# ALiBi attention, output gated by a top-4 mixture-of-experts feed-forward

A Trainium2 kernel in raw Bass, and a series of changes to it. Each change is traced through the code, then its result is given.

The kernel walks 32 (batch, head) units; every engine runs its own `phase(it, k)` through `phases`, a `Fori` over groups of four units with peeled phases at both ends. In phase k the tensor engine computes `pass1` scores of unit k + 2 for row maxima and sums, normalised transposed `pass2` scores of unit k, and `values` of unit k - 1, with one expert and a share of the shared expert interleaved two units ahead. Scores use PSUM banks 0 to 4, head outputs bank 5, and the expert work alternates between banks 6 and 7. The scalar engine takes exponentials and tanh, the vector engine maxima, clamps and gating, and gpsimd the normaliser chain, gathers and scatters. Explicit semaphores with counts per unit order the engines, and the last phases gate the projected attention by the expert sum and add the input.

## The inputs

The reference program's inputs, by name, type and shape:

~~~text
L0_attn_qkv: float32 [2, 1024, 256]
L0_attn_in_proj: float32 [768, 256]
L0_attn_in_proj_bias: float32 [768]
L0_attn_out_w: float32 [256, 256]
L0_attn_out_b: float32 [256]
L0_attn_alibi_slopes: float32 [16]
L0_ffn_w_norm: float32 [256]
L0_ffn_w_router: float32 [256, 32]
L0_ffn_w_gate: float32 [32, 256, 176]
L0_ffn_w_up: float32 [32, 256, 176]
L0_ffn_w_down: float32 [32, 176, 256]
L0_ffn_sw_gate: float32 [256, 704]
L0_ffn_sw_up: float32 [256, 704]
L0_ffn_sw_down: float32 [704, 256]
L0_ffn_w_shared_gate: float32 [256, 1]
~~~

## The kernel

This version passes the check below. Parts that the changes do not touch are left out, as marked.

~~~python
from contextlib import ExitStack
import concourse.bass as bass
from concourse import mybir
F32 = mybir.dt.float32
F32R = mybir.dt.float32r
BF16 = mybir.dt.bfloat16
I32 = mybir.dt.int32
U32 = mybir.dt.uint32
ALU = mybir.AluOpType
ACT = mybir.ActivationFunctionType
AX_X = mybir.AxisListType.X
P = 128
B, S, D = 2, 1024, 256
T = B * S
NT = T // P
NQ = S // P
KC = D // P
H = 16
DH = D // H
E, TOPK, F, CAP = 32, 4, 176, 128
FE = F // 2
FS = 704
NF = -(-FS // P)
FSZ = [min(P, FS - P * c) for c in range(NF)]
SCALE = float(DH) ** -0.5
FLOOR = 1e-10
MASK = -1e30
LN_SLOPE = -0.6931471805599453 / (1 << 23)
LN_BASE = 0.6931471805599453 * (127 - 0.0430)
LN_EPS, RMS_EPS = 1e-5, 1e-6
UNITS = B * H
SLOTS = 4
SPLIT_ROWS = 6 * DH
SHIFT = SPLIT_ROWS
ROWS = SHIFT + 3 + 12
BLK = 256
BROWS = 65
O_BANK, AUX = 5, 6
TR, SA, GU, SB, DN = range(5)
AUX_TASKS = 5
C_COL = 256
W0, XN0, R0, XF0, QK0, POS0, QK1, V0, U0 = 0, 4, 12, 14, 22, 26, 31, 39, 47
PRO_TASKS = 48
def qk_task(b, j):
    return QK1 + j if b else QK0 + j + (j >= 4)
def step_tile(s):
    return NQ - 1 - s
AHEAD = 2 * NQ
P1_BANK = [0, 2, 0, 2, 0, 1, 0, 2]
P2_BANK = [4, 4, 4, 4, 3, 3, 3, 3]
P2_LATE = [4, 0, 4, 0, 3, 0, 3, 0]
def prob_offset(s):
    return s * (s + 1) // 2 * P
VALUE_BATCH = (range(0, 7), range(7, 8))
LEAD = 2
PROJECT_BANK = [2, 6, 7, 2, 6, 7, 2, 3]
DIRECT = UNITS - NQ
def value_order(batch):
    queues = {c: [(s, c) for s in VALUE_BATCH[batch] if step_tile(s) <= NQ - 1 - c] for c in range(4)}
    filled = {c: 0 for c in queues}
    order = []
    while any(queues.values()):
        c = min((c for c in queues if queues[c]), key=lambda c: (filled[c], -c))
        s, _ = queues[c].pop(0)
        filled[c] += 2 if c >= step_tile(s) else 1
        order.append((s, c))
    return order
def build(nc, x, in_proj, in_b, out_w, out_b, slopes, w_norm, w_router, w_gate, w_up, w_down,
          sw_gate, sw_up, sw_down, w_sg, out):
    ctx = ExitStack()
    with ctx:
        def sb(name, shape, dt=F32):
            return ctx.enter_context(nc.sbuf_tensor(name, shape, dt))
        def sem(name):
            return ctx.enter_context(nc.semaphore(name))
        def dram(name, shape, dt=F32):
            return nc.dram_tensor(name, shape, dt, kind="Internal").ap()
# ... lines 78 to 84 left out
        XN = sb("XN", [P, NT, D])
        STACKS = sb("STACKS", [P, 2 * SLOTS, S], BF16)
        stf = STACKS[:, :, :].rearrange("p a s -> p (a s)").bitcast(F32)
        XF = stf.rearrange("p (t d) -> p t d", d=D)
        XNT = sb("XNT", [P, KC, T])
        XFT = sb("XFT", [P, KC, T])
        SH = XNT[:, :, :].rearrange("p a (t d) -> p (a t) d", d=D)
        ATTS = XN[:, :, :].rearrange("p t d -> p (t d)").rearrange("p (a b s) -> p a b s", b=B, a=KC)
        PROJ = [stf[:, 512 * n:512 * (n + 1)] for n in (0, 1, 4, 5)]
        VS = sb("VS", [P, UNITS, NQ * DH])
        PB = sb("PB", [P, 2, 36 * P])
        pbf = PB[:, :, :].rearrange("p a n -> p (a n)")
        OH = pbf[:, 0:1024].bitcast(BF16).rearrange("p (t k e) -> p t k e", t=NT, k=TOPK)
        PROD = pbf[:, 3072:4096].bitcast(BF16).rearrange("p (t k e) -> p t k e", t=NT, k=TOPK)
        IDS = pbf[:, 1024:3072].bitcast(BF16).rearrange("p (t k w e) -> p t k w e", t=NT, k=TOPK, w=2)
        INW = pbf[:, 0:1536].rearrange("p (a d) -> p a d", a=6)
        OW = pbf[:, 1536:2048].rearrange("p (a d) -> p a d", a=2)
        XAGAIN = SH[:, 0:NQ, :].rearrange("p t d -> p (t d)")
        QS = [STACKS[:, r, :] for r in range(SLOTS)]
        KS = [STACKS[:, SLOTS + r, :] for r in range(SLOTS)]
        WGU = [sb(f"WGU{r}", [P, KC, 2 * F]) for r in range(SLOTS)]
        STAGE = [[WGU[r][:, a, :] for r in range(SLOTS)] for a in range(2)]
        WDS = sb("WDS", [P, SLOTS, 2, D])
        WD = [WDS[0:FE, r] for r in range(SLOTS)]
        PLACE = WDS[:, :, :, :].rearrange("p r a d -> p (r a d)").bitcast(BF16)\
            .rearrange("p (h n c) -> p h n c", h=2, c=CAP)
        MOE = XFT[:, :, :].rearrange("p c n -> p (c n)")
        TANH = [WDS[:, :, :, :].rearrange("p r a d -> p (r a d)")[:, 512 * n:512 * (n + 1)] for n in range(4)]
        TANH += [VS[:, :, :].rearrange("p u n -> p (u n)")[:, 512 * n:512 * (n + 1)] for n in range(4, 8)]
        SWGH = sb("SWGH", [P, KC, FS], F32R)
        SWUH = sb("SWUH", [P, KC, FS], F32R)
        SWGL = sb("SWGL", [P, KC, FS], F32R)
        SWUL = sb("SWUL", [P, KC, FS], F32R)
        SWD = sb("SWD", [P, NF, D])
        WIT = sb("WIT", [P, KC, 3 * D])
        OWT = sb("OWT", [P, KC, D])
        RW = sb("RW", [P, KC, E + 1])
        B3 = sb("B3", [BROWS, 2 * D], BF16)
        BQK = sb("BQK", [P, 6])
        BQS = sb("BQS", [P, 6])
        IDF = sb("IDF", [P, P])
        IDB = sb("IDB", [P, P], BF16)
        MQ = sb("MQ", [P, P], BF16)
        MK = sb("MK", [P, P], BF16)
        LT = sb("LT", [P, P], BF16)
        ONEB = sb("ONEB", [P, P], BF16)
        SL = sb("SL", [H, 1])
        SLR = sb("SLR", [H, 2])
        SLB = sb("SLB", [H, 3], BF16)
        SLP = sb("SLP", [H, 3])
        vsb = VS[0:H, :, :].rearrange("p u n -> p (u n)").bitcast(BF16).rearrange("p (a s) -> p a s", s=S)
        SROW, IROW, ONER = vsb[:, 0:3, :], vsb[:, 3:7, :], vsb[:, 7, :]
        BNS = sb("BNS", [P, NT, 6])
        MV = sb("MV", [P, NT, 2])
        WNC = sb("WNC", [P, KC])
        ET = sb("ET", [P, 2, BLK])
        NRM = sb("NRM", [P, 6, NT])
# ... lines 142 to 145 left out
        LE = pbf[:, 8448:8960].rearrange("p (t e) -> p t e", e=E)
        ZS = sb("ZS", [P, NT])
        ZR = sb("ZR", [P, NT])
        SGE = sb("SGE", [P, NT])
        SG = sb("SG", [P, NT])
        IO32 = sb("IO32", [P, E])
        IDXF = sb("IDXF", [P, NT, TOPK])
        PK = sb("PK", [P, NT, TOPK])
        IOC = sb("IOC", [P, CAP], BF16)
        IOP = sb("IOP", [P, 2])
        TOK = sb("TOK", [P, E])
        DUMP = sb("DUMP", [P, E])
        TABS = sb("TABS", [P, E * 2], I32)
        TS = sb("TS", [P, KC, B])
        VSUM = sb("VSUM", [P, KC, B])
        UL = sb("UL", [P, UNITS])
        NEGM = sb("NEGM", [P, 2, NQ])
        LSUM = sb("LSUM", [P, 2, NQ])
        LNS = sb("LNS", [P, NQ])
        LEX = sb("LEX", [P, NQ])
        CC = sb("CC", [P, NQ])
        CR = sb("CR", [P, 2, NQ])
        C3 = sb("C3", [P, 3, NQ], BF16)
        CT = sb("CT", [3 * NQ, P], BF16)
        VH = sb("VH", [P, 2, NQ, 2 * DH])
        OEV = sb("OEV", [P, SLOTS, 2, P])
        SEL = OEV[:, :, :, :].rearrange("p r t q -> p (r t q)").rearrange("p (k c d) -> p k c d", k=8, c=4)
        XES = sb("XES", [P, 2 * (D + E) + KC * P])
        XE = XES[:, 0:2 * (D + E)].rearrange("p (r d) -> p r d", r=2)
        XET = XES[:, 2 * (D + E):].rearrange("p (c m) -> p c m", c=KC)
        IDX = sb("IDX", [P, SLOTS, 2], I32)
        RT = sb("RT", [P, BLK])
        HE = sb("HE", [FE, 2, CAP])
        HN = sb("HN", [CAP, F])
        HS = sb("HS", [P, NF, BLK])
        YE = sb("YE", [P, 2, D])
        BR = YE[0:1, :, :].rearrange("p a d -> p (a d)")
        BREST = VH[0:1, :, :, :].rearrange("p a t d -> p (a t d)")
        BPART = HE[0:1, :, :].rearrange("p a n -> p (a n)").bitcast(BF16)
        ZROW = HS[0:H, 0:2, :].rearrange("p a n -> p (a n)").bitcast(BF16)
        hsf = HS[:, :, :].rearrange("p a n -> p (a n)")
        WN = hsf[:, 512:512 + D]
        LG = hsf[:, 768:768 + NT * (E + 1)].rearrange("p (t e) -> p t e", e=E + 1)
        MB = RT[:, :].bitcast(BF16).rearrange("p (t e) -> p t e", e=E)
        QV = [pbf[:, o:o + 512] for o in (4096, 4608, 5120)] + [ET[:, :, :].rearrange("p a n -> p (a n)")]
        SPL = [t.bitcast(BF16).rearrange("p (a t) -> p a t", a=3)
               for t in (*(pbf[:, o:o + 768] for o in (5632, 6400, 7168)), XES[:, 0:768])]
        RING = len(SPL)
        XFH = sb("XFH", [P, KC, BLK], F32R)
        XFL = sb("XFL", [P, KC, BLK], F32R)
        SGB = sb("SGB", [P, 2])
        PSB = ctx.enter_context(nc.psum_tensor("PSB", [P, 8, 512], F32))
# ... lines 198 to 240 left out
        p1_ready = sem("p1_ready")
        max_ready = sem("max_ready")
        exp1_done = sem("exp1_done")
        p2_ready = sem("p2_ready")
        exp2_done = sem("exp2_done")
        clamp_done = sem("clamp_done")
        pv_done = sem("pv_done")
        v_ready = sem("v_ready")
        o_evacuated = sem("o_evacuated")
        o_stored = [sem(f"o_stored{r}") for r in range(SLOTS)]
        seed_ready = sem("seed_ready")
        seed_exp = sem("seed_exp")
        c_chain = sem("c_chain")
        c_parts_ready = sem("c_parts_ready")
        c_flipped = sem("c_flipped")
        c_turned = sem("c_turned")
        c_rows_ready = sem("c_rows_ready")
        aux_ready = [sem(f"aux_ready{b}") for b in range(2)]
        shared_out = sem("shared_out")
        tanh_ready = sem("tanh_ready")
# ... lines 261 to 280 left out
        fin_early = sem("fin_early")
        last_rows = [sem(f"last_rows{c}") for c in range(4)]
        fin_z = sem("fin_z")
        fin_e = sem("fin_e")
        fin_out = sem("fin_out")
        stored = sem("stored")
        added_out = sem("added_out")
        def bank(n):
            return PSB[:, n % 8, :]
        class Link:
            def __init__(self, eng, semaphore):
                self.eng, self.semaphore, self.n = eng, semaphore, 0
            def __call__(self, ins):
# ... lines 294 to 299 left out
        def products_of(n):
            return bank(n).rearrange("p (a h d) -> p a h d", a=2, d=DH)
# ... lines 302 to 304 left out
        def unit(it, k, per=1, add=0):
            return it * (SLOTS * per) + (per * k + add)
        def turn(it, k, n, per=1, add=0):
            return it * (SLOTS // n * per) + (per * (k // n) + add)
        def aux(it, k, a):
            n = AUX_TASKS * k + a
            return n % 2, it * (SLOTS * AUX_TASKS // 2) + n // 2
        def silu_index(k, task):
            return 10 * (k // SLOTS) + 3 * (k % SLOTS) + (0 if k % SLOTS == 3 else {SA: 0, GU: 1, SB: 2}[task])
        def silu(it, k, task):
            return it * 10 + silu_index(k, task)
        def aux_done(it, k, task):
# ... lines 317 to 324 left out
            return silu_done, silu(it, k, task) + 1
        def phases(eng, phase, first=2, turns=UNITS // SLOTS - 1):
            for k in range(-LEAD, first):
                phase(0, k)
            with eng.Fori(0, turns) as it:
                for k in range(first, first + SLOTS):
                    phase(it, k)
            for k in range(first + SLOTS * turns, UNITS + 1):
                phase(0, k)
        def exists(it, k):
            return not isinstance(it, int) or 0 <= k < UNITS
# ... lines 336 to 339 left out
        def _(sp):
# ... lines 341 to 378 left out
            sp.dma_start(moe_rows[0:T].rearrange("(t p) d -> p t d", p=P), XN[:, :, :]).then_inc(moe_started, 16)
            sp.dma_start(moe_rows[T:T + CAP], XN[:, 0, :]).then_inc(moe_started, 16)
            sp.wait_ge(xf_ready, NT)
            rows_t = xf_rows.rearrange("(t p) d -> p t d", p=P)
# ... lines 383 to 396 left out
            for n in range(XF0, XF0 + 8):
                sp.wait_ge(pro_free[n % 8], n // 8 + 1)
            def load_operand(t, rows, plan, alibi, u_head, u, semaphore):
                one = rows[:, bass.ds(u_head, DH), :]
                for r, part in enumerate(plan):
# ... lines 402 to 418 left out
            for r in range(RING):
                sp.wait_ge(split_stored[r], 16 * len(range(r, 8, RING)))
            store_parts(8)
            load_queries(0, 0, 0)
# ... lines 423 to 436 left out
            for r in range(RING):
                sp.wait_ge(split_stored[r], 16 * len(range(r, 16, RING)))
            def phase(it, k):
                if k >= 1 and exists(it, k + 3):
                    hold(sp, p2_ready, unit(it, k, NQ))
                    load_stack(unit(it, k, DH, 3 * DH), unit(it, k, 1, 3), (k + 3) % SLOTS)
                w = k + LEAD
                if exists(it, w - 1) and exists(it, w + 3):
                    bank_, before = aux(it, w - 1, DN)
                    hold(sp, aux_ready[bank_], before + 1)
                    load_expert(unit(it, w, 1, 3), (w + 3) % SLOTS)
                if isinstance(it, int) and k == UNITS - 1:
                    load_experts_sum()
                if exists(it, k - 1):
                    store_heads(it, k - 1)
                if exists(it, k + 1):
                    store_shift(it, k + 1)
                if isinstance(it, int) and k == DIRECT + 1:
                    load_again(0)
                if isinstance(it, int) and k == DIRECT + 2:
                    load_again(1)
            def store_shift(it, k):
                hold(sp, c_turned, unit(it, k, 1, 1))
                rows = QS[k % SLOTS]
                for a in range(3):
                    sp.dma_start(rows[SHIFT + a:SHIFT + a + 1, :].rearrange("o (t q) -> o t q", q=P),
                                 CT[NQ * a:NQ * a + NQ, :]).then_inc(c_rows_ready, 16)
            def store_heads(it, k):
                hold(sp, o_evacuated, unit(it, k, 1, 1))
# ... lines 466 to 501 left out
            out_t = out.rearrange("b (t p) d -> p (b t) d", p=P)
            late = XAGAIN.rearrange("p (t d) -> p t d", d=D)
            for g in range(NT // 4, NT // 2):
                t = 2 * g - NQ
                sp.wait_ge(fin_out, g - NT // 4 + 1)
                sp.dma_start(out_t[:, 2 * g:2 * g + 2, :], late[:, t:t + 2, :]).then_inc(stored, 16)
            sp.wait_ge(stored, 16 * (NT // 4))
            sp.wait_ge(added_out, 16 * (NT // 4))
            sp.wait_ge(x_again[0], 16)
        @block.tensor
        def _(pe):
            def begin(n):
                if n >= 8:
                    pe.wait_ge(pro_free[n % 8], n // 8)
                return bank(n)
# ... lines 517 to 582 left out
            qk(1)
            def add_bias(o, first):
                return pe.matmul(o.rearrange("p (a d) -> p a d", a=2), ONEB[0:BROWS, :],
                                 B3[:, first:first + D].unsqueeze(1).broadcast_to([BROWS, 2, D]),
# ... lines 587 to 610 left out
            for b in range(8):
                pe.wait_ge(pro_free[b], PRO_TASKS // 8)
            def pass1(it, k, s):
                i = step_tile(s)
                slot = k % SLOTS
                base = P1_BANK[s] * 512
                if s == 0:
                    pe.wait_ge(stack_loaded[slot], turn(it, k, SLOTS, 14 * 16, 14 * 16))
                used = {0: -1, 1: 0, 2: 1, 3: 2, 4: 3, 5: 3, 6: 5, 7: 4}[s]
                if k > 0 or used > 0:
                    pe.wait_ge(exp1_done, unit(it, k, NQ, used))
                if k >= 2 and s == 1:
                    pe.wait_ge(exp2_done, unit(it, k, NQ, -2 * NQ))
                w = P * (i + 1)
                q = QS[slot][0:ROWS, i * P:(i + 1) * P]
                pe.matmul(psf[:, base + i * P:base + w], IDB[:, :], MQ[:, :],
                          start=True, stop=False, skip_group_check=True)
                for c0 in reversed(range(0, w, 512)):
                    c1 = min(c0 + 512, w)
                    ins = pe.matmul(psf[:, base + c0:base + c1], q, KS[slot][0:ROWS, c0:c1],
                                    start=(c1 < w), stop=True, skip_group_check=True)
                ins.then_inc(p1_ready, 1)
            def pass2(it, k, s, ahead):
                j = step_tile(s)
                slot = k % SLOTS
                base = (P2_BANK if ahead else P2_LATE)[s] * 512
                if s == 0:
                    pe.wait_ge(c_rows_ready, unit(it, k, 48, 48))
                if s == 4 and ahead:
                    pe.wait_ge(exp1_done, unit(it, k, NQ, AHEAD + 4))
                if ahead or (s == 0 and not is_last(it, k)):
                    pe.wait_ge(exp2_done, unit(it, k, NQ, s))
                else:
                    pe.wait_ge(exp1_done, UNITS * NQ)
                    pe.wait_ge(exp2_done, unit(it, k, NQ, s - 1))
                w = P * (NQ - j)
                key = KS[slot][0:ROWS, j * P:(j + 1) * P]
                pe.matmul(psf[:, base:base + P], IDB[:, :], MK[:, :],
                          start=True, stop=False, skip_group_check=True)
                for c0 in reversed(range(0, w, 512)):
                    c1 = min(c0 + 512, w)
                    ins = pe.matmul(psf[:, base + c0:base + c1], key, QS[slot][0:ROWS, j * P + c0:j * P + c1],
                                    start=(c0 > 0), stop=True, skip_group_check=True)
                ins.then_inc(p2_ready, 1)
            def values(it, k, batch):
                par = k % 2
                if batch == 0:
                    pe.wait_ge(o_evacuated, unit(it, k))
                    pe.wait_ge(v_ready, unit(it, k, 1, 1))
                    pe.wait_ge(c_turned, unit(it, k, 1, 2) if exists(it, k + 1) else UNITS)
                pe.wait_ge(clamp_done, unit(it, k, NQ, VALUE_BATCH[batch][-1] + 1))
                for s, c in value_order(batch):
                    j, far = step_tile(s), NQ - 1 - c
                    probs = PB[:, par, prob_offset(s):prob_offset(s) + (s + 1) * P].rearrange("p (t q) -> p t q", q=P)
                    o = PSB[32 * c:32 * c + 32, O_BANK, 0:2 * P].rearrange("p (t q) -> p t q", q=P)
                    v = VH[:, par, j, :]
                    if c >= j:
                        ins = pe.matmul(o, v, probs[:, c - j:far - j + 1:far - c, :],
                                        start=False, stop=(j == 0), skip_group_check=True)
                    else:
                        ins = pe.matmul(o[:, 1, :], v, probs[:, far - j, :],
                                        start=(far == j), stop=False, skip_group_check=True)
                ins.then_inc(pv_done, 1)
# ... lines 674 to 680 left out
            def c_transpose(it, k):
                pe.wait_ge(c_parts_ready, unit(it, k, 1, 1))
                if k >= 2:
                    pe.wait_ge(c_turned, unit(it, k))
                    pe.wait_ge(o_evacuated, unit(it, k, 1, -1))
                pe.transpose(PSB[0:3 * NQ, O_BANK, C_COL:C_COL + P // 2].bitcast(BF16),
                             C3[:, :, :].rearrange("p a t -> p (a t)"), IDB[:, :]).then_inc(c_flipped, 1)
# ... lines 688 to 692 left out
            def expert_up(it, k, part):
                slot = k % SLOTS
                b, _ = aux(it, k, GU)
                o, ready = PSB[:, AUX + b, :], aux_ready[b]
                if part == 0:
                    aux_begin(it, k, GU)
                    pe.wait_ge(expert_loaded[slot], turn(it, k, SLOTS, 48, 48))
                    pe.wait_ge(xet_ready, unit(it, k, 1, 1))
                ins = pe.matmul(o[:, 0:2 * F], XET[:, part, :], WGU[slot][:, part, :],
                                start=(part == 0), stop=(part == KC - 1))
                if part:
                    ins.then_inc(ready, 1)
            def hidden_transpose(it, k):
                b, _ = aux(it, k, GU)
                o = PSB[:, AUX + b, :]
                pe.wait_ge(silu_done, silu(it, k, GU) + 1)
                for f in range(2):
                    ins = pe.transpose(o[0:FE, f * P:(f + 1) * P], HN[:, f * FE:(f + 1) * FE], IDF[:, :])
                ins.then_inc(he_flipped, 1)
# ... lines 712 to 717 left out
            def shared(it, k, task, part):
                slot, which = k % SLOTS, 0 if task == SA else 1
                b, _ = aux(it, k, task)
                o, ready = PSB[:, AUX + b, :], aux_ready[b]
                if part == 0:
                    aux_begin(it, k, task)
                if slot < 3:
                    ch = 2 * slot + which
                    m = FSZ[ch]
                    if k == 0 and ch == 0 and part == 0:
                        pe.wait_ge(sw_loaded, 16 * 10)
                        pe.wait_ge(sw_split, 2 * SLOTS)
                    if ch == 0 and part == 0:
                        pe.wait_ge(block_ready, turn(it, k, SLOTS, 2, 2))
                    high, left = (SWUH, SWUL) if part else (SWGH, SWGL)
                    for c in range(KC):
                        for w, v in ((high, XFH), (high, XFL), (left, XFH)):
                            ins = pe.matmul(o[0:m, part * BLK:(part + 1) * BLK], w[:, c, ch * P:ch * P + m],
                                            v[:, c, :], start=(c == 0 and v is XFH and w is high),
                                            stop=(c == KC - 1 and w is left))
                else:
                    if which == 0 and part == 0:
                        pe.wait_ge(silu_done, silu(it, k, GU))
                    for ch in range(3 * part, 3 * part + 3):
                        m = FSZ[ch]
                        ins = pe.matmul(o[:, 0:D], HS[0:m, ch, which * P:(which + 1) * P], SWD[0:m, ch, :],
                                        start=(ch == 0), stop=(ch == NF - 1))
                if part:
                    ins.then_inc(ready, 1)
# ... lines 747 to 776 left out
                for c in (min(t, NQ - 1 - t), min(t + 1, NQ - 2 - t)):
                    pe.wait_ge(last_rows[c], 16)
                project_part(g, 1).then_inc(fin_mm, 1)
            def phase(it, k):
                w = k + LEAD
                for s in range(NQ):
                    if exists(it, k + 2):
                        pass1(it, k + 2, s)
                    if exists(it, k):
                        pass2(it, k, s, exists(it, k + 2))
                    if s == 0 and exists(it, k - 1):
                        values(it, k - 1, 0)
                    if s == 1 and exists(it, w - 1):
                        expert_down(it, w - 1, *aux_begin(it, w - 1, DN))
                    if s == 1 and exists(it, w):
                        expert_transpose(it, w, *aux_begin(it, w, TR))
                    if s == 2 and exists(it, k - 1):
                        values(it, k - 1, 1)
                    if s in (2, 3) and exists(it, w):
                        shared(it, w, SA, s - 2)
                    if s in (4, 5) and exists(it, w):
                        expert_up(it, w, s - 4)
                    if s == 5 and exists(it, k + 1):
                        c_transpose(it, k + 1)
                    if s == 7 and exists(it, w):
                        hidden_transpose(it, w)
                    if s in (6, 7) and exists(it, w):
                        shared(it, w, SB, s - 6)
                    if isinstance(it, int) and k == UNITS - 2 and s >= NQ - 4:
                        project(s - (NQ - 4))
                    if is_last(it, k) and s in (3, 5, 7):
                        project((s + 5) // 2)
# ... lines 809 to 813 left out
        def _(act):
# ... lines 815 to 817 left out
            def evacuate(n, dst, src):
                act.activation(dst, src, ACT.Copy).then_inc(pro_free[n % 8], 1)
            act.wait_ge(stat_ready, 1)
            act.activation(NRM[:, 1, :], NRM[:, 0, :], ACT.Sqrt).then_inc(sqrt_ready, 1)
# ... lines 822 to 837 left out
            def router_exponentials():
                act.wait_ge(router_shifted, 1)
                act.activation(LE[:, :, :], LS0[:, :, :], ACT.Exp).then_inc(router_exp, 1)
                act.activation(SGE[:, :], LG[:, :, E], ACT.Tanh, scale=0.5).then_inc(router_exp, 1)
            def second_part(i):
                act.wait_ge(rest_ready, i + 1)
                act.activation(SPL[i % RING][:, 1, :], QV[i % RING], ACT.Copy).then_inc(second_ready, 1)
            def qk(b):
                for j in range(8):
# ... lines 847 to 849 left out
                    if i >= RING:
                        act.wait_ge(split_ready, i - RING + 1)
                        act.wait_ge(split_stored[i % RING], 16 * (i // RING))
                    act.activation(QV[i % RING], o, ACT.Identity, bias=BQS[:, m:m + 1], scale=scale).then_inc(qv_ready, 1)
                    act.activation(SPL[i % RING][:, 0, :], o, ACT.Identity, bias=BQS[:, m:m + 1], scale=scale)\
                        .then_inc(pro_free[n % 8], 1)
# ... lines 856 to 871 left out
            act.activation(UL[:, :].rearrange("p (b m h) -> p h m b", b=B, m=KC),
                           o[:, 64:64 + 32].rearrange("p (h m b) -> p h m b", h=8, b=B), ACT.Copy)\
                .then_inc(pro_free[U0 % 8], 1)
            def exp1(it, k, s):
                i, par = step_tile(s), k % 2
                base = P1_BANK[s] * 512
                sc = psf[:, base:base + (i + 1) * P]
                act.wait_ge(max_ready, unit(it, k, NQ, s + 1))
                if s == 0 and k >= 2:
                    act.wait_ge(c_parts_ready, unit(it, k, 1, -1))
                act.activation(sc, sc, ACT.Exp, bias=NEGM[:, par, i:i + 1],
                               accum_out=LSUM[:, par, i:i + 1]).then_inc(exp1_done, 1)
            def exp2(it, k, s, ahead):
                base = (P2_BANK if ahead else P2_LATE)[s] * 512
                if s == 0 and k >= 2:
                    act.wait_ge(pv_done, unit(it, k, 2, -2))
                act.wait_ge(p2_ready, unit(it, k, NQ, s + 1))
                act.activation(PB[:, k % 2, prob_offset(s):prob_offset(s) + (s + 1) * P],
                               psf[:, base:base + (s + 1) * P], ACT.Exp).then_inc(exp2_done, 1)
            def exp_seed(it, k):
                act.wait_ge(seed_ready, unit(it, k, 1, 1))
                act.activation(LEX[:, :], LNS[:, :], ACT.Exp).then_inc(seed_exp, 1)
            def aux_task(it, k, a):
                b, before = aux(it, k, a)
                act.wait_ge(aux_ready[b], before + 1)
                return PSB[:, AUX + b, :]
            def tanh_gate(it, k, task_, rows, cols=BLK):
                z = silu_index(k, task_)
                o = aux_task(it, k, task_)
                if z >= 2:
                    act.wait_ge(silu_done, silu(it, k, task_) - 1)
                act.activation(ET[0:rows, z % 2, 0:cols], o[0:rows, 0:cols], ACT.Tanh, scale=0.5)\
                    .then_inc(tanh_ready, 1)
            def shared(it, k, task_):
                which = 0 if task_ == SA else 1
                slot = k % SLOTS
                if slot < 3:
                    tanh_gate(it, k, task_, FSZ[2 * slot + which])
                else:
                    o = aux_task(it, k, task_)
                    t = turn(it, k, SLOTS, 2, which)
                    act.wait_ge(scale_ready, turn(it, k, SLOTS, 1, 1))
                    dst = SH[:, t, :] if isinstance(t, int) else SH[:, bass.ds(t, 1), :].rearrange("p o d -> p (o d)")
                    act.activation(dst, o[:, 0:D], ACT.Copy, scale=SGB[:, which:which + 1]).then_inc(shared_out, 1)
            def weigh(it, k):
                o = aux_task(it, k, DN)
                act.wait_ge(idx_ready, unit(it, k, 1, 1))
                if k >= 1:
                    act.wait_ge(ye_free, unit(it, k))
                act.activation(YE[:, k % 2, :], o[:, 0:D], ACT.Copy,
                               scale=XE[:, k % 2, bass.ds(unit(it, k, 1, D), 1)]).then_inc(ye_ready, 1)
            def projected(g):
                act.wait_ge(fin_mm, g + 1)
                act.activation(PROJ[g], PSB[:, PROJECT_BANK[g], :], ACT.Copy, scale=0.5).then_inc(part_out, 1)
            def tanh_sum(g):
                c = slice(512 * g, 512 * (g + 1))
                if g < NT // 2 - 1:
                    act.wait_ge(moe_loaded[g], 16)
                else:
                    act.wait_ge(fin_z, 1)
                if g == NT // 4:
                    act.wait_ge(v_ready, UNITS)
                act.activation(TANH[g], MOE[:, c], ACT.Tanh, scale=0.5).then_inc(fin_e, 1)
            def phase(it, k):
                w = k + LEAD
                for s in range(NQ):
                    if s == 0 and exists(it, w - 1):
                        shared(it, w - 1, SB)
                    if s == 2 and exists(it, w):
                        o = aux_task(it, w, TR)
                        act.activation(XET[:, :, :].rearrange("p c m -> p (c m)"), o[:, 0:D], ACT.Copy)\
                            .then_inc(xet_ready, 1)
                    if s == 4 and exists(it, w):
                        shared(it, w, SA)
                    if s == 6 and exists(it, w):
                        tanh_gate(it, w, GU, CAP, F)
                    if exists(it, k):
                        exp2(it, k, s, exists(it, k + 2))
                    if s == 0 and isinstance(it, int) and k == UNITS - 2:
                        exp_seed(it, k + 1)
                    if s == 1 and exists(it, w - 1):
                        weigh(it, w - 1)
                    if s == 1 and exists(it, k + 1) and not (isinstance(it, int) and k == UNITS - 2):
                        exp_seed(it, k + 1)
                    if exists(it, k + 2):
                        exp1(it, k + 2, s)
                    if isinstance(it, int) and k == UNITS - 2 and s >= NQ - 3:
                        projected(s - (NQ - 3))
                    if isinstance(it, int) and k == UNITS - 1 and s == 0:
                        projected(3)
                    if isinstance(it, int) and k == UNITS - 1:
                        for g in ((0,), (), (1,), (2,), (), (3,), (4,), (5, 6))[s]:
                            tanh_sum(g)
            phases(act, phase)
            tanh_sum(NT // 2 - 1)
            act.wait_ge(o_evacuated, UNITS)
            d0 = (UNITS - 1 - DIRECT) * DH
            rows = ATTS[d0:d0 + DH, 1, 1, :].rearrange("d (t q) -> d t q", q=P)
            for c in (1, 3):
                act.dma_start(rows[:, c:NQ - c:NQ - 1 - 2 * c, :], OEV[32 * c:32 * c + DH, (UNITS - 1) % SLOTS, :, :])\
                    .then_inc(last_rows[c], 16)
        @block.vector
        def _(dve):
# ... lines 975 to 1124 left out
                dve.tensor_reduce(NEGM[:, par, i:i + 1], psf[:, base:base + (i + 1) * P], AX_X, ALU.max,
                                  negate=True).then_inc(max_ready, 1)
            def clamp(it, k, s):
                dve.wait_ge(exp2_done, unit(it, k, NQ, s + 1))
                p = PB[:, k % 2, prob_offset(s):prob_offset(s) + (s + 1) * P]
                dve.tensor_scalar(p, p, FLOOR, 0.0, ALU.subtract, ALU.max).then_inc(clamp_done, 1)
            def turn_shift(it, k):
                dve.wait_ge(c_flipped, unit(it, k, 1, 1))
                if k >= 1:
                    dve.wait_ge(c_rows_ready, unit(it, k, 48))
                dve.tensor_copy(CT[:, :], PSB[0:3 * NQ, O_BANK, C_COL:C_COL + P // 2].bitcast(BF16))\
                    .then_inc(c_turned, 1)
            def silu_up(it, k, task_, dst, rows, cols=BLK):
                b, _ = aux(it, k, task_)
                z = silu_index(k, task_)
                n = silu(it, k, task_)
                psum = PSB[0:rows, AUX + b, :]
                if not (isinstance(n, int) and n == 0):
                    dve.wait_ge(silu_done, n)
                dve.wait_ge(tanh_ready, n + 1)
                dve.scalar_tensor_tensor(out=RT[0:rows, 0:cols], in0=ET[0:rows, z % 2, 0:cols], scalar=1.0,
                                         in1=psum[:, 0:cols], op0=ALU.add, op1=ALU.mult).then_inc(silu_chain, 1)
                dve.wait_ge(silu_chain, n + 1)
                dve.scalar_tensor_tensor(out=dst, in0=RT[0:rows, 0:cols], scalar=0.5, in1=psum[:, cols:2 * cols],
                                         op0=ALU.mult, op1=ALU.mult).then_inc(silu_done, 1)
            def shared(it, k, task_):
                slot = k % SLOTS
                if slot == 3:
                    return
                ch = 2 * slot + (0 if task_ == SA else 1)
                if ch == 0 and k >= SLOTS:
                    b, before = aux(it, k - 1, SB)
                    dve.wait_ge(aux_ready[b], before + 1)
                silu_up(it, k, task_, HS[0:FSZ[ch], ch, :], FSZ[ch])
            def hidden_turned(it, k):
                b, _ = aux(it, k, GU)
                dve.wait_ge(he_flipped, unit(it, k, 1, 1))
                if exists(it, k - 1):
                    down, before = aux(it, k - 1, DN)
                    dve.wait_ge(aux_ready[down], before + 1)
                dve.tensor_copy(HE[:, :, :].rearrange("p f c -> p (f c)"), PSB[0:FE, AUX + b, 0:2 * P]).then_inc(he_ready, 1)
            def evacuate_heads(it, k):
                slot = k % SLOTS
                dve.wait_ge(pv_done, unit(it, k, 2, 2))
                dve.wait_ge(o_stored[slot], turn(it, k, SLOTS, 64, 64))
                u = unit(it, k)
                ul = UL[:, u:u + 1] if isinstance(u, int) else UL[:, bass.ds(u, 1)]
                dve.tensor_scalar(OEV[:, slot, :, :], PSB[:, O_BANK, 0:2 * P].rearrange("p (t q) -> p t q", q=P),
                                  ul, None, ALU.add).then_inc(o_evacuated, 1)
            dve.wait_ge(pro_free[U0 % 8], U0 // 8 + 1)
            def gate(g):
                c = slice(512 * g, 512 * (g + 1))
                dve.wait_ge(fin_e, g + 1)
                dve.scalar_tensor_tensor(out=MOE[:, c], in0=TANH[g], scalar=1.0, in1=MOE[:, c],
                                         op0=ALU.add, op1=ALU.mult).then_inc(fin_gate, 1)
            def last_sum():
                c = slice(512 * (NT // 2 - 1), 512 * (NT // 2))
                dve.wait_ge(moe_loaded[NT // 2 - 1], 16)
                dve.tensor_tensor(MOE[:, c], MOE[:, c], SH.rearrange("p t d -> p (t d)")[:, c], ALU.add).then_inc(fin_z, 1)
            def early_product(g):
                dve.wait_ge(part_out, g + 1)
                dve.wait_ge(fin_gate, g + 1)
                dve.tensor_tensor(TANH[g], PROJ[g], MOE[:, 512 * g:512 * (g + 1)], ALU.mult).then_inc(fin_early, 1)
            def product(g):
                c = slice(512 * g, 512 * (g + 1))
                dve.wait_ge(fin_mm, g + 1)
                dve.wait_ge(fin_gate, g + 1)
                dve.scalar_tensor_tensor(out=TANH[g], in0=PSB[:, PROJECT_BANK[g], :], scalar=0.5, in1=MOE[:, c],
                                         op0=ALU.mult, op1=ALU.mult).then_inc(fin_product, 1)
            def add_input(g):
                n = g - NT // 4
                x_late = XAGAIN[:, 512 * n:512 * (n + 1)]
                dve.wait_ge(x_again[1], 16)
                dve.wait_ge(fin_product, n + 1)
                dve.tensor_tensor(x_late, x_late, TANH[g], ALU.add).then_inc(fin_out, 1)
            def phase(it, k):
                w = k + LEAD
                for s in range(NQ):
                    if isinstance(it, int) and k == UNITS and s == 1:
                        for g in (4, 5):
                            gate(g)
                    if s > 0 and exists(it, k):
                        clamp(it, k, s - 1)
                    if exists(it, k + 2):
                        row_max(it, k + 2, s)
                    if s == 0 and exists(it, w - 1):
                        shared(it, w - 1, SB)
                    if s == 0 and exists(it, k - 1):
                        clamp(it, k - 1, NQ - 1)
                    if s == 3 and exists(it, k - 1):
                        evacuate_heads(it, k - 1)
                    if isinstance(it, int) and k == UNITS - 1 and s >= 3:
                        if s == 4:
                            last_sum()
                        else:
                            gate((0, 0, 1, 2, 3)[s - 3])
                    if s == 4 and exists(it, w):
                        shared(it, w, SA)
                    if s == 5 and exists(it, k + 1):
                        turn_shift(it, k + 1)
                    if s == 6 and exists(it, w):
                        if w >= 1:
                            dve.wait_ge(he_flipped, unit(it, w))
                        silu_up(it, w, GU, HN[:, :], CAP, F)
                    if s == 7 and exists(it, w):
                        hidden_turned(it, w)
            phases(dve, phase)
            for g in range(6, NT // 2):
                gate(g)
            for g in range(NT // 4):
                early_product(g)
            for g in range(NT // 4, NT // 2):
                product(g)
                add_input(g)
        @block.gpsimd
        def _(pool):
            link = Link(pool, pool_self)
# ... lines 1242 to 1363 left out
            def add_shared(it, k):
# ... lines 1365 to 1367 left out
                rows = moe_rows[bass.ds(turn(it, k, SLOTS, BLK, -BLK), BLK), :].rearrange("(t p) d -> p t d", p=P)
                pool.dma_start(rows, tiles, accum_op=ALU.add).then_inc(shared_added, 16)
            def scatter(it, k):
                slot, par = k % SLOTS, k % 2
# ... lines 1372 to 1387 left out
            def phase(it, k):
                w = k + LEAD
                if exists(it, k + 1):
                    chain(it, k + 1)
                if exists(it, w - 1):
                    scatter(it, w - 1)
                if exists(it, k + 1):
                    prepare_values(it, k + 1)
                if exists(it, w + 1):
                    gather(it, w + 1)
                if exists(it, w) and w % SLOTS == 0:
                    copy_scales(it, w)
                    if w >= SLOTS:
                        add_shared(it, w)
                if exists(it, w) and w % SLOTS == SLOTS - 1 and exists(it, w + 1):
                    b, before = aux(it, w - 1, SB)
                    hold(pool, aux_ready[b], before + 1)
                    copy_block(it, w + 1)
            phases(pool, phase, 1)
            pool.wait_ge(x_again[0], 16)
            out_t = out.rearrange("b (t p) d -> p (b t) d", p=P)
            for g in range(NT // 4):
                pool.wait_ge(fin_early, g + 1)
                pool.dma_start(out_t[:, 2 * g:2 * g + 2, :], TANH[g].rearrange("p (t d) -> p t d", d=D), accum_op=ALU.add)\
                    .then_inc(added_out, 16)
_INS = ['L0_attn_qkv', 'L0_attn_in_proj', 'L0_attn_in_proj_bias', 'L0_attn_out_w', 'L0_attn_out_b',
        'L0_attn_alibi_slopes', 'L0_ffn_w_norm', 'L0_ffn_w_router', 'L0_ffn_w_gate', 'L0_ffn_w_up',
        'L0_ffn_w_down', 'L0_ffn_sw_gate', 'L0_ffn_sw_up', 'L0_ffn_sw_down', 'L0_ffn_w_shared_gate']
def kernel(**inputs):
    import numpy as _np
    import concourse.bacc as _bacc
# ... lines 1419 to 1422 left out
    for name in _INS:
        a = _np.ascontiguousarray(inputs[name])
        arrays[f"in_{name}_dram"] = a
        args.append(nc.dram_tensor(f"in_{name}_dram", a.shape, _mybir.dt.from_np(a.dtype), kind="ExternalInput").ap())
    args.append(nc.dram_tensor("out_0_dram", (B, S, D), _mybir.dt.float32, kind="ExternalOutput").ap())
# ... lines 1428 to 1431 left out
~~~

## The check

Each version is built for the chip and then run in the instruction-level simulator with its race detector on. The run must end, and the outputs must be finite and agree with the reference within bounds. A version can fail by a data race (a PSUM bank conflict among them), a semaphore race, a deadlock, NaN or inf, wrong values, a read of memory that it has not written, or a refusal by the build. The simulator fills memory that was never written with NaN and refuses most reads of bytes that still belong to an earlier tile.

## Change 1, to the kernel above

~~~diff
--- before.py
+++ after.py
@@ -937,10 +937,6 @@
                 for s in range(NQ):
                     if s == 0 and exists(it, w - 1):
                         shared(it, w - 1, SB)
-                    if s == 2 and exists(it, w):
-                        o = aux_task(it, w, TR)
-                        act.activation(XET[:, :, :].rearrange("p c m -> p (c m)"), o[:, 0:D], ACT.Copy)\
-                            .then_inc(xet_ready, 1)
                     if s == 4 and exists(it, w):
                         shared(it, w, SA)
                     if s == 6 and exists(it, w):
@@ -1128,6 +1124,10 @@
                 dve.wait_ge(exp2_done, unit(it, k, NQ, s + 1))
                 p = PB[:, k % 2, prob_offset(s):prob_offset(s) + (s + 1) * P]
                 dve.tensor_scalar(p, p, FLOOR, 0.0, ALU.subtract, ALU.max).then_inc(clamp_done, 1)
+            def turn_rows(it, k):
+                b, before = aux(it, k, TR)
+                dve.wait_ge(aux_ready[b], before + 1)
+                dve.tensor_copy(XET[:, :, :].rearrange("p c m -> p (c m)"), PSB[:, AUX + b, 0:D]).then_inc(xet_ready, 1)
             def turn_shift(it, k):
                 dve.wait_ge(c_flipped, unit(it, k, 1, 1))
                 if k >= 1:
@@ -1201,8 +1201,8 @@
                 w = k + LEAD
                 for s in range(NQ):
                     if isinstance(it, int) and k == UNITS and s == 1:
-                        for g in (4, 5):
-                            gate(g)
+                        for g in range(2):
+                            early_product(g)
                     if s > 0 and exists(it, k):
                         clamp(it, k, s - 1)
                     if exists(it, k + 2):
@@ -1211,6 +1211,8 @@
                         shared(it, w - 1, SB)
                     if s == 0 and exists(it, k - 1):
                         clamp(it, k - 1, NQ - 1)
+                    if s == 2 and exists(it, w):
+                        turn_rows(it, w)
                     if s == 3 and exists(it, k - 1):
                         evacuate_heads(it, k - 1)
                     if isinstance(it, int) and k == UNITS - 1 and s >= 3:
~~~

The change moves the copy into `XET` from the scalar engine to a vector-engine function `turn_rows`, and replaces `gate(4)` and `gate(5)` in the last phase with `early_product(0)` and `early_product(1)`. Two things are to be checked: whether `XET` is no longer read by `expert_up` when `turn_rows` rewrites it, and whether each group is gated and multiplied exactly once, with `fin_gate` reaching every awaited count.

`expert_up` reads `XET` at steps 4 and 5, and its second part raises `aux_ready`. `tanh_gate` waits for that at step 6, and `silu_up` for `GU` waits for `tanh_ready` on the vector queue. `turn_rows` for the next expert stands at step 2 of the following phase, so the read is over.

At `k == UNITS - 1` gates 0 to 3 run; at `k == UNITS` `early_product(0)` writes `TANH[0]`, a view of `WDS`, and raises `fin_early` to 1. gpsimd then starts the DMA that reads `TANH[0]`. The tail still runs `gate(6)`, `gate(7)` and `for g in range(NT // 4): early_product(g)`. The second `early_product(0)` rewrites `TANH[0]` after waiting only for `part_out` and `fin_gate`; `added_out` is awaited on the sync engine alone. The write races the DMA's read.

The bytes rewritten are the same, but a chip would still hang: `gate(4)` and `gate(5)` are gone, `fin_gate` stops at 6, and `product(6)` waits for 7. That wait stands behind the racing write.

Verdict: it fails with a data race.

Result: the version failed with a data race.

~~~text
RaceCondition: Single-core race (core 0)
WRITE(WDS) without proper synchronization with prior op READ(WDS) that updates added_out to 16, but this WRITE only waited on added_out >= 0. The prior op is SDMA packets on SWDGE queue 0 (qPoolDynamic) engines 0,1,2,3,4,5,6,7,8,9,10,11,12,13,14,15 (#71 on engine 0).
Prior Instruction I-5146 :  PL DMACopy wait:S[fin_early]>=1 out=[dt.float32@out_0_dram_set:[[256, 128], [32768, 2], [1, 256]]] in=[dt.float32@WDS_set:[[2048, 128], [256, 2], [1, 256]]] queue=qPoolDynamic mode=Copy oob_is_err=True cce_op=AluOpType.add single_packet=False ant_dge_precooked=False  update:S[added_out]+=16
[cut]
~~~

## Change 2, to the kernel above

~~~diff
--- before.py
+++ after.py
@@ -50,11 +50,20 @@
 P2_BANK = [4, 4, 4, 4, 3, 3, 3, 3]
 P2_LATE = [4, 0, 4, 0, 3, 0, 3, 0]
 def prob_offset(s):
-    return s * (s + 1) // 2 * P
+    return 9 * P * s if s < NQ // 2 else P * (10 * (NQ - 1 - s) + 1)
+def diagonal(probs, tiles):
+    n = len(tiles)
+    if tiles.start < NQ // 2:
+        first, step, at = prob_offset(tiles.start), 9 * P, 0
+    else:
+        first, step, at = prob_offset(tiles[-1]) - 9 * P, 10 * P, 9 * P
+    return probs[:, first:first + step * n].rearrange("p (n c) -> p n c", c=step)[:, :, at:at + P]
+FILLED = (range(0, 4), range(4, 7))
 VALUE_BATCH = (range(0, 7), range(7, 8))
 LEAD = 2
 PROJECT_BANK = [2, 6, 7, 2, 6, 7, 2, 3]
 DIRECT = UNITS - NQ
+AGAIN = range(DIRECT + 1, DIRECT + 6)
 def value_order(batch):
     queues = {c: [(s, c) for s in VALUE_BATCH[batch] if step_tile(s) <= NQ - 1 - c] for c in range(4)}
     filled = {c: 0 for c in queues}
@@ -244,6 +253,7 @@
         p2_ready = sem("p2_ready")
         exp2_done = sem("exp2_done")
         clamp_done = sem("clamp_done")
+        fill_done = sem("fill_done")
         pv_done = sem("pv_done")
         v_ready = sem("v_ready")
         o_evacuated = sem("o_evacuated")
~~~

The change gives `prob_offset` a new formula for placing the probability blocks in `PB`, and adds `diagonal`, `FILLED`, `AGAIN` and the semaphore `fill_done`. Two things are to be checked: whether the eight blocks of `(s + 1) * P` columns stay disjoint and within `36 * P`, and whether the earlier views of `PB`, such as `SPL` and `LE`, are finished with before `exp2` writes their bytes in the new order.

In units of P columns, steps 0 to 3 start at 0, 9, 18 and 27, and steps 4 to 7 at 31, 21, 11 and 1. With s + 1 units each, the blocks in address order are step 0 [0, 1), 7 [1, 9), 1 [9, 11), 6 [11, 18), 2 [18, 21), 5 [21, 27), 3 [27, 31) and 4 [31, 36). They tile 36 exactly. `exp2`, `clamp` and `values` all address through `prob_offset`, and for `k >= 2` step 0 waits for `pv_done` at 2k - 2, which frees the whole half.

Unit 0's first `exp2` needs `pass2(it, 0, 0)`, which waits for `c_rows_ready` at 48. The sync engine issues `store_shift` only after `split_stored[r]` reached 64 for each r, so all 16 splits have left `SPL`. `LE` covers units 30 to 33 of the second half, first overwritten by unit 1's steps 3 and 4. The count of 48 also rests on `turn_shift(it, 0)` and `c_transpose(it, 0)`, which run behind the vector and tensor prologues, and VectorE's queue is strict FIFO by the Trainium skill's PSUM page, so those engines' prologue reads of `PB` are over.

Verdict: it passes the check.

Result: the version passed the check.

## Change 3, to the kernel above

~~~diff
--- before.py
+++ after.py
@@ -900,7 +900,7 @@
                 o = aux_task(it, k, task_)
                 if z >= 2:
                     act.wait_ge(silu_done, silu(it, k, task_) - 1)
-                act.activation(ET[0:rows, z % 2, 0:cols], o[0:rows, 0:cols], ACT.Tanh, scale=0.5)\
+                act.activation(ET[0:rows, z % 2, :], o[0:rows, 0:BLK], ACT.Tanh, scale=0.5)\
                     .then_inc(tanh_ready, 1)
             def shared(it, k, task_):
                 which = 0 if task_ == SA else 1
@@ -944,7 +944,7 @@
                     if s == 4 and exists(it, w):
                         shared(it, w, SA)
                     if s == 6 and exists(it, w):
-                        tanh_gate(it, w, GU, CAP, F)
+                        tanh_gate(it, w, GU, FE)
                     if exists(it, k):
                         exp2(it, k, s, exists(it, k + 2))
                     if s == 0 and isinstance(it, int) and k == UNITS - 2:
@@ -959,8 +959,11 @@
                         projected(s - (NQ - 3))
                     if isinstance(it, int) and k == UNITS - 1 and s == 0:
                         projected(3)
-                    if isinstance(it, int) and k == UNITS - 1:
-                        for g in ((0,), (), (1,), (2,), (), (3,), (4,), (5, 6))[s]:
+                    if isinstance(it, int) and k == UNITS - 1 and s == NQ - 2:
+                        for g in range(2):
+                            tanh_sum(g)
+                    if isinstance(it, int) and k == UNITS - 1 and s == NQ - 1:
+                        for g in range(2, NT // 2 - 1):
                             tanh_sum(g)
             phases(act, phase)
             tanh_sum(NT // 2 - 1)
~~~

The change makes `tanh_gate` always process `BLK` columns, passes `FE` rows for the `GU` task, and moves the `tanh_sum` calls to the last two steps of the final unit. Two things are to be checked: whether `tanh_gate` writes every element of `ET` that `silu_up` reads for `GU`, and whether `fin_e` reaches the counts `gate` awaits without the scalar engine first needing later vector work.

`expert_up` puts 128 token slots on the rows of `o[:, 0:2 * F]`, with the gate in columns 0 to 175. `silu_up(it, w, GU, HN[:, :], CAP, F)` reads `ET[0:rows, z % 2, 0:cols]` with 128 rows and 176 columns. The new call passes `FE`, 176 // 2 = 88, as `rows`, so `tanh_gate` writes 256 columns of rows 0 to 87. The columns suffice; rows 88 to 127 are not written. For unit 1 `silu_index` gives 4, so the half is 0, last filled over 128 rows by unit 0's `SB`, index 2. Forty token slots are therefore gated by a shared-expert tanh: finite, but not theirs.

`gate(0)` holds the vector queue at step 3 of `k == UNITS - 1` until `fin_e` is 1. The scalar engine's `exp2` at steps 3 to 6 needs `p2_ready`, and `pass2` there waits for `exp1_done` and `exp2_done` only. `tanh_sum` is reached at step 6, in the same group order, so the counts arrive. Nothing blocks, and the wrong rows of `HN` flow into the output.

Verdict: it gives wrong values.

Result: the version gave wrong values.

~~~text
output 0 (2, 1024, 256): relative error 2.239e-01 (under 2e-2 is asked for); farthest at (0, 651, 251): 3598.72216796875 for 719.5975341796875
~~~

## Change 4, to the kernel above

~~~diff
--- before.py
+++ after.py
@@ -780,10 +780,13 @@
             def phase(it, k):
                 w = k + LEAD
                 for s in range(NQ):
-                    if exists(it, k + 2):
+                    ahead = exists(it, k + 2) and exists(it, k - 1)
+                    if exists(it, k + 2) and not (s == 1 and ahead):
                         pass1(it, k + 2, s)
                     if exists(it, k):
                         pass2(it, k, s, exists(it, k + 2))
+                    if s == 0 and ahead:
+                        pass1(it, k + 2, 1)
                     if s == 0 and exists(it, k - 1):
                         values(it, k - 1, 0)
                     if s == 1 and exists(it, w - 1):
@@ -796,7 +799,7 @@
                         shared(it, w, SA, s - 2)
                     if s in (4, 5) and exists(it, w):
                         expert_up(it, w, s - 4)
-                    if s == 5 and exists(it, k + 1):
+                    if s == 4 and exists(it, k + 1):
                         c_transpose(it, k + 1)
                     if s == 7 and exists(it, w):
                         hidden_transpose(it, w)
~~~

On the tensor engine, the change issues `pass1(it, k + 2, 1)` right after `pass2(it, k, 0)` where `ahead` holds, and moves `c_transpose` from step 5 to step 4. Two things are to be checked: whether the earlier `pass1` writes its PSUM banks only after their previous readers finish, and whether `c_parts_ready` and `o_evacuated` reach the counts `c_transpose` awaits without tensor work queued behind it.

`pass1(it, k + 2, 1)` starts at `P1_BANK[1]` = 2 and is 7 × 128 = 896 columns wide, so it writes banks 2 and 3. Unit k + 1's scores there were consumed by `exp1`, itself behind `max_ready`, and the wait for `exp1_done` at 8(k + 2) covers all eight. Unit k - 1's pass-2 scores used bank 3 at steps 4 to 7; `exp2_done` at 8k covers them. Both counts belong to phase k - 1. `pass2(it, k, 0)` writes bank 4, and `pass1` step 0 banks 0 and 1.

`c_transpose(it, k + 1)` needs `o_evacuated` at k, raised by `evacuate_heads(it, k - 1)` at vector step 3, whose `pv_done` at 2k comes from `values(it, k - 1, 1)` at tensor step 2. For `c_parts_ready`, `exp_seed(it, k + 1)` sits at scalar step 0 or 1, behind tensor steps 0 and 1. No awaited count needs later tensor work. The TensorE page of the Trainium skill has matmuls complete in program order, so bank 5's sums are closed before the transpose writes it.

Verdict: it passes the check.

Result: the version passed the check.

## Change 5, to the kernel above

~~~diff
--- before.py
+++ after.py
@@ -937,10 +937,6 @@
                 for s in range(NQ):
                     if s == 0 and exists(it, w - 1):
                         shared(it, w - 1, SB)
-                    if s == 2 and exists(it, w):
-                        o = aux_task(it, w, TR)
-                        act.activation(XET[:, :, :].rearrange("p c m -> p (c m)"), o[:, 0:D], ACT.Copy)\
-                            .then_inc(xet_ready, 1)
                     if s == 4 and exists(it, w):
                         shared(it, w, SA)
                     if s == 6 and exists(it, w):
@@ -1128,6 +1124,10 @@
                 dve.wait_ge(exp2_done, unit(it, k, NQ, s + 1))
                 p = PB[:, k % 2, prob_offset(s):prob_offset(s) + (s + 1) * P]
                 dve.tensor_scalar(p, p, FLOOR, 0.0, ALU.subtract, ALU.max).then_inc(clamp_done, 1)
+            def turn_rows(it, k):
+                b, before = aux(it, k, TR)
+                dve.wait_ge(aux_ready[b], before + 1)
+                dve.tensor_copy(XET[:, :, :].rearrange("p c m -> p (c m)"), PSB[:, AUX + b, 0:D]).then_inc(xet_ready, 1)
             def turn_shift(it, k):
                 dve.wait_ge(c_flipped, unit(it, k, 1, 1))
                 if k >= 1:
@@ -1211,6 +1211,8 @@
                         shared(it, w - 1, SB)
                     if s == 0 and exists(it, k - 1):
                         clamp(it, k - 1, NQ - 1)
+                    if s == 2 and exists(it, w):
+                        turn_rows(it, w)
                     if s == 3 and exists(it, k - 1):
                         evacuate_heads(it, k - 1)
                     if isinstance(it, int) and k == UNITS - 1 and s >= 3:
@@ -1229,10 +1231,10 @@
                     if s == 7 and exists(it, w):
                         hidden_turned(it, w)
             phases(dve, phase)
-            for g in range(6, NT // 2):
+            for g in range(2, NT // 4):
+                early_product(g)
+            for g in range(NT // 4, NT // 2):
                 gate(g)
-            for g in range(NT // 4):
-                early_product(g)
             for g in range(NT // 4, NT // 2):
                 product(g)
                 add_input(g)
~~~

The change moves the copy into `XET` from the scalar engine to a vector-engine function `turn_rows`, and rewrites the loops after `phases(dve, phase)` to run `early_product` on groups 2 and 3 and `gate` on groups 4 to 7. Two things are to be checked: whether `turn_rows` rewrites `XET` only after `expert_up` has read it, and whether each `gate` and `early_product` runs exactly once, with `fin_early` reaching `NT // 4`.

`expert_up` reads `XET` at steps 4 and 5 and raises `aux_ready`. That releases `tanh_gate`, and `silu_up` awaits its `tanh_ready` at vector step 6. `turn_rows` for the next expert comes at step 2 of the following phase on the same queue, so it rewrites `XET` after the read.

At `k == UNITS`, step 1, the phase still runs `gate(4)` and `gate(5)`, which rewrite slices of `MOE`, a view of `XFT`, in place and bring `fin_gate` to 5 and 6. The new tail runs `early_product(2)` and `early_product(3)`, waiting for `fin_gate` at 3 and 4, then `gate(4)` again. It waits only for `fin_e` at 5, a scalar-engine count, so no wait covers the first `gate(4)`'s write. The VectorE page of the Trainium skill says the DRAIN does not make a same-engine read after write safe. The second read of `MOE` is a race.

Ordered, it would still gate the slice twice. Groups 0 and 1 get no `early_product`, so `fin_early` ends at 2 while gpsimd waits for 3; that hang needs the queue to run out, so the race is met first.

Verdict: it fails with a data race.

Result: the version failed with a data race.

~~~text
RaceCondition: Single-core race (core 0)
READ(XFT) without proper synchronization with prior op WRITE(XFT) which is DVE instruction #1066, but this READ is only synchronized with DVE instructions through #1065.
Prior Instruction I-4291 : DVE TensorScalarPtr wait:S[fin_e]>=5 out=[dt.float32@XFT_set+2048:[[4096, 128], [1, 512]]] in=[dt.float32@VS_set+2048:[[4096, 128], [1, 512]], 1, dt.float32@XFT_set+2048:[[4096, 128], [1, 512]]] op0=AluOpType.add reverse0=False op1=AluOpType.mult reverse1=False apply_transpose=False is_tensor_scalar_addr=False is_scalar_tensor_tensor=True is_tensor_tensor_scan=False negate_second_output=False  update:S[fin_gate]++1
[cut]
~~~
